# A change to a kernel

A Trainium2 kernel in raw Bass. Each change is traced through the code before it is run; then its result is given, and at the end why.

## The inputs

From the reference program:

~~~python
kernel_name = 'mk_seq_postln_d1_jaxref_r4_c0add1'
_drawn_inputs = setup_inputs
def setup_inputs(seed: int=0):
    np.random.seed(seed)
    _w = jnp.asarray
    def _L0_attn_setup():
        import jax, jax.numpy as jnp
        import numpy as np
        HIDDEN = 256
        STATE = 16
        BATCH = 4
        SEQ = 1024
        LN_EPS = 1e-05
        key = jax.random.key(seed)
        k_x, k_a, k_b, k_c, k_d = jax.random.split(key, 5)
        x = jax.random.normal(k_x, (BATCH, SEQ, HIDDEN), dtype=jnp.float32)
        A = jax.random.normal(k_a, (STATE, STATE), dtype=jnp.float32) * 0.1
        B = jax.random.normal(k_b, (STATE, HIDDEN), dtype=jnp.float32) * 0.1
        C = jax.random.normal(k_c, (HIDDEN, STATE), dtype=jnp.float32) * 0.1
        D = jax.random.normal(k_d, (HIDDEN, HIDDEN), dtype=jnp.float32) * 0.1
        gamma = jnp.ones((HIDDEN,), dtype=jnp.float32)
        beta = jnp.zeros((HIDDEN,), dtype=jnp.float32)
        return {'x': x, 'A': A, 'B': B, 'C': C, 'D': D, 'gamma': gamma, 'beta': beta}
    _L0_attn_in = _L0_attn_setup()
    def _L0_ffn_setup():
        import jax, jax.numpy as jnp
        import numpy as np
        BLOCK = 16
        _GRID = jnp.array([0.0, 0.5, 1.0, 1.5, 2.0, 3.0, 4.0, 6.0], dtype=jnp.float32)
        _MID = jnp.array([0.25, 0.75, 1.25, 1.75, 2.5, 3.5, 5.0], dtype=jnp.float32)
        def fp4_quant_dequant(x):
            shape = x.shape
            xb = x.reshape(shape[:-1] + (shape[-1] // BLOCK, BLOCK))
            scale = jnp.max(jnp.abs(xb), axis=-1, keepdims=True) / 6.0
            scale = jnp.maximum(scale, jnp.float32(1e-12))
            xn = xb / scale
            idx = jnp.searchsorted(_MID, jnp.abs(xn))
            q = _GRID[idx] * jnp.sign(xn) * scale
            return q.reshape(shape)
        def fp4_linear(x, w):
            xq = fp4_quant_dequant(x)
            wq = fp4_quant_dequant(w)
            return jnp.einsum('bsk,nk->bsn', xq, wq)
        key = jax.random.key(seed)
        k1, k2, k3, k4 = jax.random.split(key, 4)
        H, I = (256, 704)
        x = jax.random.normal(k1, (4, 1024, H), dtype=jnp.float32)
        w_gate = jax.random.normal(k2, (I, H), dtype=jnp.float32) * 0.02
        w_up = jax.random.normal(k3, (I, H), dtype=jnp.float32) * 0.02
        w_down = jax.random.normal(k4, (H, I), dtype=jnp.float32) * 0.02
        return {'x': x, 'w_gate': w_gate, 'w_up': w_up, 'w_down': w_down}
    _L0_ffn_in = _L0_ffn_setup()
    _d = {'L0_attn_x': _L0_attn_in['x'], 'L0_attn_A': _L0_attn_in['A'], 'L0_attn_B': _L0_attn_in['B'], 'L0_attn_C': _L0_attn_in['C'], 'L0_attn_D': _L0_attn_in['D'], 'L0_attn_gamma': _L0_attn_in['gamma'], 'L0_attn_beta': _L0_attn_in['beta'], 'L0_ffn_w_gate': _L0_ffn_in['w_gate'], 'L0_ffn_w_up': _L0_ffn_in['w_up'], 'L0_ffn_w_down': _L0_ffn_in['w_down']}
    _x0 = _d['L0_attn_x']
    _d['L0_attn_x'] = jax.random.normal(jax.random.fold_in(jax.random.key(seed), 1), (4, 2048, 256), dtype=_x0.dtype)
    del _x0
    return _d
def setup_inputs(seed=0):
    import zlib
    import numpy as np
    out = dict(_drawn_inputs(seed))
    spreads = {'L0_attn_gamma': (1.0, 0.2), 'L0_attn_beta': (0.0, 0.1)}
    factors = {}
    for name, (base, spread) in spreads.items():
        noise = np.random.default_rng([zlib.crc32(name.encode()), seed]).standard_normal(out[name].shape)
        drawn = base * np.exp(spread * noise) if base else spread * noise
        out[name] = jnp.asarray(drawn.astype(out[name].dtype))
    for name, factor in factors.items():
        out[name] = (out[name] * factor).astype(out[name].dtype)
    return out
~~~

## The kernel

This version passes the check below. Parts that the changes do not touch are left out, as marked.

~~~python
from contextlib import ExitStack
import concourse.bass as bass
from concourse import mybir
F32 = mybir.dt.float32
F32R = mybir.dt.float32r
ALU = mybir.AluOpType
ACT = mybir.ActivationFunctionType
AX_X = mybir.AxisListType.X
P = 128
CHUNK = 8
SUPER = 8
BLOCK = 16
# ... lines 13 to 18 left out
def ssm_fp4_ffn(nc, x, A, B, C, D, gamma, beta, w_gate, w_up, w_down, out):
    BATCH, SEQ, H = x.shape
    N = A.shape[0]
    FF = w_gate.shape[0]
    KH = H // P
    HALVES = BATCH * SEQ // (P * CHUNK)
    TILES = HALVES * CHUNK
    CHUNKS = BATCH * SEQ // CHUNK
# ... lines 27 to 33 left out
    PAIRS = CHUNKS // 512
    BPP = BATCH // PAIRS
    HB = H // BLOCK
    FB = FF // BLOCK
    FH = FF // 2
    GU = 2 * FF
# ... lines 40 to 42 left out
    assert CHUNK * N == P and SUPER == CHUNK and SUPERS == P and H == 2 * P and FF == 704 and PAIRS == 2 and 2 * GU // P == 22
    WG_ROWS = GU // P
    W_COLS = WG_ROWS * H + KH * FF
    W_PIECES = [(0, 3 * H), (3 * H, 3 * H), (6 * H, 3 * H), (9 * H, 2 * H),
                (WG_ROWS * H, FF), (WG_ROWS * H + FF, FF)]
    W_GROUPS = [(0, "gu", 0, 2), (1, "gu", 2, 2), (1, "gu", 4, 2), (2, "gu", 6, 2), (2, "gu", 8, 1),
                (3, "gu", 9, 2), (4, "dA", 0, 0), (4, "dB", 0, 0), (5, "dA", 1, 0), (5, "dB", 1, 0)]
    STATES_AFTER = {11: 0, 19: 1}
    GROUPS_FROM = max(STATES_AFTER)
# ... lines 52 to 59 stand in the diff
            return ctx.enter_context(nc.sbuf_tensor(name, shape, dt))
        def bank(name):
            return ctx.enter_context(nc.psum_tensor(name, [P, 512], F32))
        def sem(name):
            return ctx.enter_context(nc.semaphore(name))
        ident = sb("ident", [P, P])
        negIdent = sb("negIdent", [P, P], F32R)
        neg_half = sb("neg_half", [P, 1])
# ... lines 68 to 74 stand in the diff
        wdHi = sb("wdHi", [P, NKD, H], F32R)
        wdLo = sb("wdLo", [P, NKD, H], F32R)
        xT = sb("xT", [P, CHUNK, KH, CHUNKS])
        statesHi = sb("statesHi", [P, CHUNKS], F32R)
        statesLo = sb("statesLo", [P, CHUNKS], F32R)
        dRaw = sb("dRaw", [P, KH, H])
        cRaw = sb("cRaw", [P, KH, N])
        aRaw = sb("aRaw", [N, N])
        bRaw = sb("bRaw", [N, H])
        csum = sb("csum", [P, 4])
        power = sb("power", [N, 2 * SQUARES, N])
        qRev = sb("qRev", [N, CHUNK + 1, N])
        gPad = sb("gPad", [P, KH, 2 * P - N])
# ... lines 88 to 97 left out
        def view(width):
            at = used[0]
            used[0] += width
            assert used[0] <= 2 * W_COLS + 2 * CHUNK * H
            return scratch[:, at:at + width]
        hx = view(2 * FF).rearrange("p (b k) -> p b k", b=2)
        hm = view(2 * FF).rearrange("p (b k) -> p b k", b=2)
        silu = view(2 * FF).rearrange("p (b k) -> p b k", b=2)
        x1 = view(CHUNK * H).rearrange("p (b k) -> p b k", b=CHUNK)
        xq = view(2 * H).rearrange("p (b k) -> p b k", b=2)
        xm = view(2 * H).rearrange("p (b k) -> p b k", b=2)
        x1p = view(RING * H).rearrange("p (b k) -> p b k", b=RING)
        xb = view(RING * H).rearrange("p (b k) -> p b k", b=RING)
        junk = view(H)
        xtHi = sb("xtHi", [P, 2, KH, P], F32R)
        xtLo = sb("xtLo", [P, 2, KH, P], F32R)
        htHi = sb("htHi", [P, 2, NKD, P], F32R)
# ... lines 115 to 120 stand in the diff
        xTile = view(RING * H).rearrange("p (b k) -> p b k", b=RING)
        outTile = view(RING * H).rearrange("p (b k) -> p b k", b=RING)
        ms1 = sb("ms1", [P, CHUNK]); ve1t = sb("ve1t", [P, CHUNK]); rs1 = sb("rs1", [P, CHUNK])
        sum2 = sb("sum2", [P, CHUNK]); nm2t = sb("nm2t", [P, CHUNK]); ss2 = sb("ss2", [P, CHUNK])
        ve2t = sb("ve2t", [P, CHUNK]); rs2 = sb("rs2", [P, CHUNK])
# ... lines 126 to 139 stand in the diff
        s_wload = [sem(f"s_wload{q}") for q in range(4)]
        s_xload = [sem("s_xload0"), sem("s_xload1")]
        s_const = sem("s_const"); s_qpad0 = sem("s_qpad0"); s_qpad = sem("s_qpad"); s_cstack = sem("s_cstack")
        s_dT = sem("s_dT"); s_dDone = sem("s_dDone")
        s_pw = sem("s_pw"); s_pwc = sem("s_pwc"); s_g = sem("s_g"); s_gc = sem("s_gc")
        s_xt = sem("s_xt"); s_xtc = sem("s_xtc")
        s_loc = sem("s_loc"); s_last = sem("s_last"); s_neg = sem("s_neg")
        s_link = [sem("s_link0"), sem("s_link1")]; s_linkc = [sem("s_linkc0"), sem("s_linkc1")]
        s_st_ps = sem("s_st_ps"); s_sthi = sem("s_sthi"); s_states = sem("s_states")
# ... lines 149 to 156 stand in the diff
        s_x1 = sem("s_x1"); s_amx = sem("s_amx"); s_xnx = sem("s_xnx"); s_mx = sem("s_mx")
        s_gx = sem("s_gx"); s_qx = sem("s_qx"); s_tx = sem("s_tx"); s_xhi = sem("s_xhi"); s_xlo = sem("s_xlo")
        s_gate = [sem("s_gate0"), sem("s_gate1")]; s_up = [sem("s_up0"), sem("s_up1")]
        s_silu = [sem("s_silu0"), sem("s_silu1")]; s_h = [sem("s_h0"), sem("s_h1")]
        s_amh = sem("s_amh"); s_xnh = sem("s_xnh"); s_mh = sem("s_mh"); s_gh = sem("s_gh"); s_qh = sem("s_qh")
        s_ta = sem("s_ta"); s_tb = sem("s_tb"); s_hia = sem("s_hia"); s_hib = sem("s_hib")
        s_loa = sem("s_loa"); s_lob = sem("s_lob"); s_dn = sem("s_dn")
        s_r = sem("s_r"); s_nm3 = sem("s_nm3"); s_sq3 = sem("s_sq3"); s_ve3 = sem("s_ve3")
        s_pow3 = sem("s_pow3"); s_out = sem("s_out")
        s_sub = sem("s_sub"); s_xam = sem("s_xam"); s_xsc = sem("s_xsc"); s_xsum = sem("s_xsum")
        s_ham = sem("s_ham"); s_hsc = sem("s_hsc"); s_hsum = sem("s_hsum")
        s_dve = sem("s_dve")
        s_act = sem("s_act")
# ... lines 170 to 177 left out
        def run(eng, ops, after={}):
            last = max(lag for _, lag in ops)
            def step(h, i, inside):
                for op, lag in ops:
                    if inside or 0 <= CHUNK * h + i - lag < TILES:
                        op(h, i - lag)
            for h in range(PEELED):
                for i in range(CHUNK):
                    step(h, i, False)
                    for extra in after.get(CHUNK * h + i, ()):
                        extra()
            with eng.Fori(PEELED, HALVES) as h:
                for i in range(CHUNK):
                    step(h, i, True)
            for i in range(last):
                step(HALVES, i, False)
        def done(h, m):
            return h * CHUNK + (m + 1)
        def done_dma(h, m):
            return h * (16 * CHUNK // RING) + 16 * (m // RING + 1)
        def w_target(g, low):
            _, what, k, n = W_GROUPS[g]
# ... lines 200 to 207 left out
        def as_f32(ap):
            return ap.bitcast(F32)
        SPP = SUPERS // PAIRS
        def last_chunks(p, c):
            cols = fLast[:, p * SPP * SUPER:(p + 1) * SPP * SUPER]
# ... lines 213 to 217 left out
        def _(sp):
# ... lines 219 to 237 left out
            sp.dma_start(wg[0:part, full, :], w_gate[full * P:FF, :]).then_inc(s_wload[1], 16)
            sp.dma_start(wg[part:P, full, :], w_up[0:P - part, :]).then_inc(s_wload[1], 16)
            load_x(2)
            sp.dma_start(wg[:, full + 1:WG_ROWS, :],
                         w_up[P - part:FF, :].rearrange("(r p) k -> p r k", p=P)).then_inc(s_wload[2], 16)
            load_x(3)
            sp.dma_start(wX[:, WG_ROWS * H:].rearrange("p (r k) -> p r k", k=FF),
                         w_down.rearrange("(r p) k -> p r k", p=P)).then_inc(s_wload[3], 16)
            sp.dma_start(gamma_b[:, :], gamma.unsqueeze(0).to_broadcast([P, H])).then_inc(s_bcast, 16)
            sp.dma_start(beta_b[:, :], beta.unsqueeze(0).to_broadcast([P, H])).then_inc(s_bcast, 16)
            sp.wait_ge(s_dDone, 2)
            for q, part_ in enumerate((cHi, cLo, cHi)):
                sp.dma_start(as_f32(cStack[N * q:N * q + N, :]), as_f32(part_)).then_inc(s_cstack, 16)
            sp.wait_ge(s_qpad0, 1)
            sp.wait_ge(s_gc, KH)
            for c in range(SUPER):
                r = SUPER - 1 - c
                sp.dma_start(qPad[N * r:N * r + N, c // 4, c % 4, :],
                             qRev[:, 0:CHUNK, :].rearrange("p a n -> p (a n)")).then_inc(s_qpad, 16)
            for h in range(4, HALVES):
                load_x(h)
# ... lines 259 to 265 stand in the diff
                rows = slice(N * (CHUNK - 1 - j), N * (CHUNK - j))
                for q, part_ in enumerate((statesHi, statesHi, statesLo)):
                    sp.dma_start(as_f32(stTile[N * q:N * q + N, r, :]), as_f32(part_[rows, cols])).then_inc(s_ld[r], 16)
            sp.wait_ge(s_xtc, 4)
            for tile in range(RING):
                load_columns(0, tile)
            sp.wait_ge(s_states, 1)
            load_states(0, 0)
            sp.wait_ge(s_xt, 4 * HALVES)
            sp.wait_ge(s_wlo, len(W_GROUPS))
            def load(h, m):
                j, r = m % CHUNK, m % RING
                tile = h * CHUNK + m
                if not isinstance(tile, int) or tile >= RING:
                    sp.wait_ge(s_y, done(h, m - RING))
                    sp.wait_ge(s_xb, done(h, m - RING))
                    load_columns(h, m)
                if isinstance(tile, int) and tile == PEELED * CHUNK - 1:
                    sp.wait_ge(s_states, PAIRS)
# ... lines 285 to 295 left out
        def _(pool):
# ... lines 297 to 325 left out
            def add_beta(h, m):
                r = m % RING
                pool.wait_ge(s_ldx[r], done_dma(h, m))
                nc.gpsimd.tensor_tensor(xb[:, r, :], xTile[:, r, :], beta_b[:, :], ALU.add).then_inc(s_xb, 1)
# ... lines 330 to 335 left out
            def x_norm(h, m):
                pool.wait_ge(s_amx, done(h, m))
                nc.gpsimd.tensor_tensor(blocks(xq[:, m % 2, :]), blocks(x1[:, m % CHUNK, :]),
                                        each_block(xRc[:, m % 4, :], HB), ALU.mult).then_inc(s_xnx, 1)
            def x_scale(h, m):
                pool.wait_ge(s_gx, done(h, m))
                nc.gpsimd.tensor_tensor(blocks(xm[:, m % 2, :]), blocks(xm[:, m % 2, :]),
                                        each_block(xSc[:, m % 4, :], HB), ALU.mult).then_inc(s_qx, 1)
            def h_norm(h, m):
                pool.wait_ge(s_amh, done(h, m))
                nc.gpsimd.tensor_tensor(blocks(hx[:, m % 2, :]), blocks(hx[:, m % 2, :]),
                                        each_block(hRc[:, m % 4, :], FB), ALU.mult).then_inc(s_xnh, 1)
            def h_scale(h, m):
# ... lines 349 to 354 stand in the diff
                pool.wait_ge(s_pow3, done(h, m))
                nc.gpsimd.tensor_scalar(outTile[:, r, :], x1[:, j, :], nm3t[:, j:j + 1], rs3[:, j:j + 1],
                                        ALU.add, ALU.mult).then_inc(s_out, 1)
            pow1 = rstd(ve1t, rs1, s_ve1, s_pow1)
            pow2 = rstd(ve2t, rs2, s_ve2, s_pow2)
            pow3_alone = rstd(ve3t, rs3, s_ve3, s_pow3)
            def pow3(h, m):
                tile = h * CHUNK + m
# ... lines 363 to 370 stand in the diff
                act.wait_ge(s_pw, k)
                nc.scalar.copy(dst, up[0][0:N, cols[0]:cols[1]].rearrange("p (a n) -> p a n", n=N)).then_inc(s_pwc, 1)
            def powers(e):
# ... lines 374 to 384 left out
            def g_copy():
                for c in range(KH):
                    act.wait_ge(s_g, c + 1)
                    nc.scalar.copy(gPad[:, c, 0:P], gate[c][:, 0:P]).then_inc(s_gc, 1)
            act.wait_ge(s_small, 64)
            act.wait_ge(s_const, 2)
            nc.scalar.copy(power[:, 0, :], aRaw[:, :]).then_inc(s_pwc, 1)
# ... lines 392 to 427 left out
            def mean_square(h, m):
# ... lines 429 to 445 left out
            def spread(buf, ring, mean, dst, ready, signal):
                def op(h, m):
                    j = m % CHUNK
                    act.wait_ge(ready, done(h, m))
                    nc.scalar.activation(junk, buf[:, m % ring, :], ACT.Square, bias=mean[:, j:j + 1],
                                         accum_out=dst[:, j:j + 1]).then_inc(signal, 1)
                return op
# ... lines 453 to 458 stand in the diff
            def silu_half(a):
                def op(h, m):
                    act.wait_ge(s_gate[a], done(h, m))
                    nc.scalar.activation(silu[:, m % 2, a * FH:(a + 1) * FH], gate[a][:, 0:FH],
                                         ACT.Silu).then_inc(s_silu[a], 1)
                return op
            def h_abs(h, m):
                act.wait_ge(s_xnh, done(h, m))
                nc.scalar.activation(hm[:, m % 2, :], hx[:, m % 2, :], ACT.Abs, scale=MAGIC).then_inc(s_mh, 1)
            def h_hi_a(h, m):
                act.wait_ge(s_ta, done(h, m))
                nc.scalar.copy(htHi[:, m % 2, 0:KDA, :].rearrange("p c k -> p (c k)"), ta[:, :]).then_inc(s_hia, 1)
            def h_hi_b(h, m):
                act.wait_ge(s_tb, done(h, m))
                nc.scalar.copy(htHi[0:96, m % 2, KDA:, :].rearrange("p c k -> p (c k)"),
                               tb[0:96, 0:2 * P]).then_inc(s_hib, 1)
            def h_lo_b(h, m):
                act.wait_ge(s_sub, done(h, m))
                nc.scalar.copy(htLo[0:96, m % 2, KDA:, :].rearrange("p c k -> p (c k)"),
                               tb[0:96, 0:2 * P]).then_inc(s_lob, 1)
            ve1 = plus_eps(ms1, ve1t, 1.0, s_sq1, s_ve1)
            ve2 = plus_eps(ss2, ve2t, 1.0 / H, s_sq2, s_ve2)
            ve3 = plus_eps(ss3, ve3t, 1.0 / H, s_sq3, s_ve3)
            nm2 = neg_mean(sum2, nm2t, s_x1p, s_nm2)
# ... lines 483 to 491 stand in the diff
            def own(ins):
                dve_own[0] += 1
                ins.then_inc(s_dve, 1)
                dve.wait_ge(s_dve, dve_own[0])
            dve.wait_ge(s_const, 2)
            nc.vector.tensor_scalar(negIdent[:, :], ident[:, :], -1.0, None, ALU.mult).then_inc(s_neg, 1)
            dve.wait_ge(s_dT, 1)
# ... lines 499 to 506 stand in the diff
            own(nc.vector.tensor_scalar(csum[0:N, 1:2], csum[0:N, 0:1], -1.0 / H, None, ALU.mult))
            own(nc.vector.tensor_scalar(cHi, ta[0:N, 0:H], csum[0:N, 1:2], None, ALU.add))
            nc.vector.scalar_tensor_tensor(out=cLo, in0=ta[0:N, 0:H], scalar=csum[0:N, 1:2], in1=as_f32(cHi),
                                           op0=ALU.add, op1=ALU.subtract).then_inc(s_dDone, 1)
            def w_scales(k):
# ... lines 512 to 514 left out
                for q, (first, count) in enumerate(((0, 1), (1, 3), (2, 1), (4, 1))):
                    if k == first:
                        dve.wait_ge(s_wload[q], 16 * count)
                own(nc.vector.tensor_reduce(am, blocks(wX[:, at:at + n]), AX_X, ALU.max, apply_absolute_value=True))
                nc.vector.tensor_scalar(sc, am, SIXTH, MIN_SCALE, ALU.mult, ALU.max)
                own(nc.vector.tensor_scalar(up_, am, SIXTH_UP, MIN_SCALE, ALU.mult, ALU.max))
# ... lines 521 to 528 left out
            def w_lo(g):
                dve.wait_ge(s_whi, g + 1)
                hi, _ = w_target(g, 0)
                dst, src = w_target(g, 1)
                nc.vector.tensor_tensor(dst, src, as_f32(hi), ALU.subtract).then_inc(s_wlo, 1)
            def link(p, k):
                bank_ = chainBank[p]
                ent = enter[:, p * SPP:(p + 1) * SPP]
                mine = carry[:, p * BPP:(p + 1) * BPP, :]
                dve.wait_ge(s_link[p], k + 1)
                if k == 0:
                    ins = nc.vector.tensor_copy(ent, bank_[:, 0:SPP])
                elif k == 1:
                    dve.wait_ge(s_last, p + 1)
                    ins = nc.vector.tensor_tensor(mine[:, :, 1:], by_batch(bank_[0:N, 0:SPP]),
                                                  last_chunks(p, SUPER - 1), ALU.add)
                elif k < ROUNDS + 2:
                    d = 2 ** (k - 2)
                    ins = nc.vector.tensor_tensor(mine[:, :, 1 + d:], mine[:, :, 1 + d:],
                                                  by_batch(bank_[0:N, 0:SPP])[:, :, 0:SPB - d], ALU.add)
                else:
                    ins = nc.vector.tensor_tensor(ent, ent, bank_[:, 0:SPP], ALU.add)
                ins.then_inc(s_linkc[p], 1)
            def states_lo(p):
                dve.wait_ge(s_sthi, p + 1)
                cols = slice(p * 512, (p + 1) * 512)
                nc.vector.tensor_tensor(statesLo[:, cols], fBank[p][:, :], as_f32(statesHi[:, cols]),
                                        ALU.subtract).then_inc(s_states, 1)
# ... lines 557 to 561 left out
            for u in range(GROUPS_FROM, 4 * HALVES):
                if u - GROUPS_FROM < len(W_GROUPS):
                    w_lo(u - GROUPS_FROM)
                if 0 <= u - CHAIN_FROM < LINKS - 1:
                    link(0, u - CHAIN_FROM)
            states_lo(0)
            dve.wait_ge(s_bcast, 32)
            def scale_gamma(h, m):
                j, r = m % CHUNK, m % RING
                dve.wait_ge(s_pow1, done(h, m))
                nc.vector.scalar_tensor_tensor(out=x1p[:, r, :], in0=yb[:, 0:H], scalar=rs1[:, j:j + 1],
                                               in1=gamma_b[:, :], op0=ALU.mult, op1=ALU.mult).then_inc(s_u, 1)
            def add_x(h, m):
                j, r = m % CHUNK, m % RING
                dve.wait_ge(s_xb, done(h, m))
                dve.wait_ge(s_u, done(h, m))
# ... lines 578 to 588 stand in the diff
                                        apply_absolute_value=True).then_inc(s_xam, 1)
            def x_scale(h, m):
                dve.wait_ge(s_xam, done(h, m))
                nc.vector.tensor_scalar(xSc[:, m % 4, :], xAm[:, m % 4, :], SIXTH, MIN_SCALE, ALU.mult,
                                        ALU.max).then_inc(s_xsc, 1)
            def x_recip(h, m):
                dve.wait_ge(s_xsc, done(h, m))
                nc.vector.reciprocal(xRc[:, m % 4, :], xSc[:, m % 4, :]).then_inc(s_amx, 1)
            def x_sum(h, m):
                v, mg = xq[:, m % 2, :], xm[:, m % 2, :]
                dve.wait_ge(s_mx, done(h, m))
                nc.vector.scalar_tensor_tensor(out=v, in0=mg, scalar=LEAST, in1=v, op0=ALU.max,
                                               op1=ALU.add).then_inc(s_xsum, 1)
            def x_grid(h, m):
                v, mg = xq[:, m % 2, :], xm[:, m % 2, :]
                dve.wait_ge(s_xsum, done(h, m))
                nc.vector.scalar_tensor_tensor(out=mg, in0=mg, scalar=LEAST, in1=v, op0=ALU.max,
                                               op1=ALU.subtract, reverse1=True).then_inc(s_gx, 1)
            def x_lo(h, m):
# ... lines 608 to 611 left out
            def times_up(a):
                def op(h, m):
                    cols = slice(a * FH, (a + 1) * FH)
                    dve.wait_ge(s_silu[a], done(h, m))
                    dve.wait_ge(s_up[a], done(h, m))
                    nc.vector.tensor_tensor(hx[:, m % 2, cols], silu[:, m % 2, cols], up[a][:, 0:FH],
                                            ALU.mult).then_inc(s_h[a], 1)
                return op
            def h_max(h, m):
# ... lines 621 to 624 left out
            def h_scale(h, m):
# ... lines 626 to 628 left out
            def h_recip(h, m):
                dve.wait_ge(s_hsc, done(h, m))
                nc.vector.reciprocal(hRc[:, m % 4, :], hSc[:, m % 4, :]).then_inc(s_amh, 1)
            def h_sum(h, m):
                v, mg = hx[:, m % 2, :], hm[:, m % 2, :]
                dve.wait_ge(s_mh, done(h, m))
                nc.vector.scalar_tensor_tensor(out=v, in0=mg, scalar=LEAST, in1=v, op0=ALU.max,
                                               op1=ALU.add).then_inc(s_hsum, 1)
            def h_grid(h, m):
                v, mg = hx[:, m % 2, :], hm[:, m % 2, :]
                dve.wait_ge(s_hsum, done(h, m))
                nc.vector.scalar_tensor_tensor(out=mg, in0=mg, scalar=LEAST, in1=v, op0=ALU.max,
                                               op1=ALU.subtract, reverse1=True).then_inc(s_gh, 1)
            def h_lo_a(h, m):
                dve.wait_ge(s_hia, done(h, m))
                nc.vector.tensor_tensor(htLo[:, m % 2, 0:KDA, :].rearrange("p c k -> p (c k)"), ta[:, :],
                                        as_f32(htHi[:, m % 2, 0:KDA, :]).rearrange("p c k -> p (c k)"),
                                        ALU.subtract).then_inc(s_loa, 1)
            def add_x1(h, m):
                j = m % CHUNK
                dve.wait_ge(s_dn, done(h, m))
# ... lines 650 to 660 stand in the diff
            pe.wait_ge(s_const, 2)
            for c in range(KH):
                for k in range(KH):
                    ins = nc.tensor.transpose(db[:, c * H + k * P:c * H + (k + 1) * P],
                                              dRaw[:, k, c * P:(c + 1) * P], ident[:, :])
            ins.then_inc(s_dT, 1)
            for k in range(KH):
                ins = nc.tensor.transpose(ta[0:N, k * P:(k + 1) * P], cRaw[:, k, :], ident[:, :])
            ins.then_inc(s_dT, 1)
# ... lines 670 to 674 left out
            def powers(e):
                pe.wait_ge(s_pwc, copies[0])
                if e == 0:
                    nc.tensor.transpose(up[0][0:N, 0:N], aRaw[:, :], ident[0:N, 0:N]).then_inc(s_pw, 1)
# ... lines 679 to 681 left out
                ins = nc.tensor.matmul(up[0][0:N, N:2 * N], pw(e - 1), pwT(e - 1), start=True, stop=True)
# ... lines 683 to 685 left out
                if e <= LOG_C + LOG_S:
                    rev, e0 = (qRev, e) if e <= LOG_C else (sRev, e - LOG_C)
                    n_new = 2 ** (e0 - 1)
                    ins = nc.tensor.matmul(up[0][0:N, 2 * N:(2 + n_new) * N], pw(e - 1),
# ... lines 690 to 699 left out
            def x_transposes(u):
# ... lines 701 to 705 left out
                to = [yb, up[1]][u % 2]
                for q in range(2 * KH):
                    ins = nc.tensor.transpose(to[:, q * P:(q + 1) * P],
                                              xRaw[:, h % 2, (t * KH + q) * P:(t * KH + q + 1) * P], ident[:, :])
                ins.then_inc(s_xt, 1)
            def w_transposes(g):
# ... lines 712 to 715 left out
                to = wbanks[g % 3]
                if what == "gu":
                    for q in range(n * KH):
                        at = k * H + q * P
                        ins = nc.tensor.transpose(to[:, q * P:(q + 1) * P], wM[:, at:at + P], ident[:, :])
                else:
                    for q, (row, rows) in enumerate(KD[:KDA] if what == "dA" else KD[KDA:]):
# ... lines 723 to 738 stand in the diff
                to = chainBank[p]
                mine = carry[:, p * BPP:(p + 1) * BPP, :]
                if k == 0:
                    pe.wait_ge(s_last, p + 1)
                    pe.wait_ge(s_pwc, copies[0])
                    for c in range(SUPER - 1):
                        ins = nc.tensor.matmul(to[:, 0:SPP], flat(sRev[:, 2 + c:2 + c + SUPER, :]), last_chunks(p, c),
                                               start=(c == 0), stop=(c == SUPER - 2))
                    ins.then_inc(s_link[p], 1)
                    return
                pe.wait_ge(s_linkc[p], k)
                if k == 1:
                    nc.tensor.matmul(to[0:N, 0:SPP], pwT(LOG_C), enter[0:N, p * SPP:(p + 1) * SPP],
                                     start=True, stop=True).then_inc(s_link[p], 1)
                elif k < ROUNDS + 2:
                    nc.tensor.matmul(to[0:N, 0:SPP], pwT(LOG_C + LOG_S + k - 2), mine[:, :, 1:],
                                     start=True, stop=True).then_inc(s_link[p], 1)
                elif k == ROUNDS + 2:
                    nc.tensor.matmul(to[:, 0:SPP], flat(sRev[:, 1:1 + SUPER, :]), mine[:, :, 0:SPB],
                                     start=True, stop=True).then_inc(s_link[p], 1)
                else:
                    pe.wait_ge(s_qpad, 16 * SUPER)
                    cols = fBank[p][:, :].rearrange("p (s c) -> p s c", c=SUPER)
                    for c in range(SUPER):
                        ins = nc.tensor.matmul(cols[:, :, c], qPad[:, c // 4, c % 4, :], enter[:, p * SPP:(p + 1) * SPP],
                                               start=False, stop=True, skip_group_check=True)
                    ins.then_inc(s_st_ps, 1)
            for u in range(4 * HALVES):
# ... lines 767 to 771 left out
                if u in STATES_AFTER:
                    chunk_states(STATES_AFTER[u])
                if u == GROUPS_FROM:
                    pe.wait_ge(s_dDone, 2)
                if 0 <= u - GROUPS_FROM < len(W_GROUPS):
# ... lines 777 to 801 stand in the diff
                if not isinstance(tile, int) or tile >= 3:
                    pe.wait_ge(s_lob, done(h, m - 3))
                elif tile >= 1:
                    pe.wait_ge(s_xlo, done(h, m - 1))
                for c in range(KH):
                    ins = nc.tensor.transpose(tb[:, c * P:(c + 1) * P], xm[:, m % 2, c * P:(c + 1) * P], ident[:, :])
                ins.then_inc(s_tx, 1)
            def ffn_up(banks, weights_at, ready, signal, a):
                def op(h, m):
                    tile = h * CHUNK + m
                    cols = slice(weights_at + a * FH, weights_at + (a + 1) * FH)
                    pe.wait_ge(s_xlo, done(h, m))
                    if not isinstance(tile, int) or tile >= 1:
                        pe.wait_ge(ready[a], done(h, m - 1))
                    split_products(banks[a][:, 0:FH],
                                   [((xtHi[:, m % 2, c, :], xtLo[:, m % 2, c, :]),
                                     (wguHi[:, c, cols], wguLo[:, c, cols])) for c in range(KH)]).then_inc(signal[a], 1)
                return op
            def h_turn_a(h, m):
# ... lines 821 to 826 left out
                for q, (row, rows) in enumerate(KD[:KDA]):
                    ins = nc.tensor.transpose(ta[0:rows, q * P:(q + 1) * P], hm[:, m % 2, row:row + rows], ident[:, :])
                ins.then_inc(s_ta, 1)
            def h_turn_b(h, m):
# ... lines 831 to 837 left out
                for q, (row, rows) in enumerate(KD[KDA:]):
                    ins = nc.tensor.matmul(tb[0:rows, q * P:(q + 1) * P], hm[:, m % 2, row:row + rows], ident[:, :],
                                           is_transpose=True, start=(q == 0), stop=True, skip_group_check=True)
                ins.then_inc(s_tb, 1)
            def h_minus_hi(h, m):
                pe.wait_ge(s_hib, done(h, m))
                nc.tensor.matmul(tb[0:96, 0:2 * P], negIdent[0:96, 0:96],
                                 htHi[0:96, m % 2, KDA:, :].rearrange("p c k -> p (c k)"),
                                 start=False, stop=True, skip_group_check=True).then_inc(s_sub, 1)
            def ffn_down(h, m):
# ... lines 848 to 852 left out
                else:
                    pe.wait_ge(s_states, PAIRS)
                split_products(db[:, 0:H],
# ... lines 856 to 867 stand in the diff
_OUTS = [((4, 2048, 256), 'float32')]
def kernel(**inputs):
    import numpy as _np
# ... lines 871 to 886 left out
~~~

## The check

Each version is built for the chip and then run in the instruction-level simulator with its race detector on. The run must end, and the outputs must be finite and agree with the reference within bounds. A version can fail by a data race, a semaphore race, a deadlock, NaN or inf, wrong values, a read of memory that it has not written, or a refusal by the build. The simulator fills memory that was never written with NaN and refuses most reads of bytes that still belong to an earlier tile.

## Change 1, to the kernel above

~~~diff
--- before.py
+++ after.py
@@ -52,8 +52,9 @@
     CHAIN_FROM = GROUPS_FROM + 2
     LINKS = ROUNDS + 4
     ABS_AFTER = {9: (0,), 11: (1, 2), 15: (3,), 19: (4, 5)}
-    FILL_STATES = {-1: (2,), 0: (3,)}
-    FILL_CHAIN = {1: (0, 1, 2), 2: (3, 4, 5, 6, 7), 3: (8,)}
+    PART_FROM = 4 * (HALVES - KH)
+    FILL_STATES = {-1: range(0, 4), 0: range(4, CHUNK)}
+    FILL_CHAIN = {1: (0, 1, 2, 3), 2: (4, 5, 6, 7), 3: (8,)}
     RING = 4
     with ExitStack() as ctx:
         def sb(name, shape, dt=F32):
@@ -68,7 +69,8 @@
         eps = sb("eps", [P, 1])
         gamma_b = sb("gamma_b", [P, H])
         beta_b = sb("beta_b", [P, H])
-        dT = sb("dT", [P, KH, H])
+        dHi = sb("dHi", [P, KH, H], F32R)
+        dLo = sb("dLo", [P, KH, H], F32R)
         cStack = sb("cStack", [3 * N, H], F32R)
         wguHi = sb("wguHi", [P, KH, GU], F32R)
         wguLo = sb("wguLo", [P, KH, GU], F32R)
@@ -115,6 +117,8 @@
         htLo = sb("htLo", [P, 2, NKD, P], F32R)
         xtTile = sb("xtTile", [P, RING, KH, P])
         stTile = sb("stTile", [3 * N, RING, P], F32R)
+        tHi = sb("tHi", [P, 2, KH, P], F32R)
+        tLo = sb("tLo", [P, 2, KH, P], F32R)
         qPad = htHi[:, :, 0:SUPER // 2, :].bitcast(F32)
         cHi = xtHi[0:N, 0, :, :].rearrange("p c k -> p (c k)")
         cLo = xtLo[0:N, 0, :, :].rearrange("p c k -> p (c k)")
@@ -126,14 +130,14 @@
         sum3 = sb("sum3", [P, CHUNK]); nm3t = sb("nm3t", [P, CHUNK]); ss3 = sb("ss3", [P, CHUNK])
         ve3t = sb("ve3t", [P, CHUNK]); rs3 = sb("rs3", [P, CHUNK])
         xAm = sb("xAm", [P, 4, HB]); xSc = sb("xSc", [P, 4, HB]); xRc = sb("xRc", [P, 4, HB])
-        hAm = sb("hAm", [P, 4, FB]); hSc = sb("hSc", [P, 4, FB]); hRc = sb("hRc", [P, 4, FB])
+        hAm, hSc, hRc = (view(4 * FB).rearrange("p (b k) -> p b k", b=4) for _ in range(3))
         gate = [bank("gate0"), bank("gate1")]
         up = [bank("up0"), bank("up1")]
         yb = bank("yb")
         db = bank("db")
         ta = bank("ta")
         tb = bank("tb")
-        wbanks = [ta, tb, db]
+        wbanks = [ta, tb, gate[1]]
         fBank = [gate[0], db]
         chainBank = [up[0], ta]
         s_small = sem("s_small"); s_bcast = sem("s_bcast")
@@ -149,8 +153,10 @@
         s_wam = sem("s_wam"); s_wxn = sem("s_wxn"); s_wm = sem("s_wm"); s_wg = sem("s_wg")
         s_wq = sem("s_wq"); s_wt = sem("s_wt"); s_whi = sem("s_whi"); s_wlo = sem("s_wlo")
         s_ld = [sem(f"s_ld{r}") for r in range(RING)]
+        s_ldt = [sem(f"s_ldt{r}") for r in range(RING)]
         s_ldx = [sem(f"s_ldx{r}") for r in range(RING)]
         s_st = [sem(f"s_st{r}") for r in range(RING)]
+        s_thi = sem("s_thi"); s_tlo = sem("s_tlo")
         s_y = sem("s_y"); s_sq1 = sem("s_sq1"); s_ve1 = sem("s_ve1"); s_pow1 = sem("s_pow1")
         s_u = sem("s_u"); s_xb = sem("s_xb"); s_x1p = sem("s_x1p")
         s_nm2 = sem("s_nm2"); s_sq2 = sem("s_sq2"); s_ve2 = sem("s_ve2"); s_pow2 = sem("s_pow2")
@@ -259,7 +265,7 @@
             def load_columns(h, m):
                 j, r = m % CHUNK, m % RING
                 cols = bass.ds((h + m // CHUNK) * P, P)
-                sp.dma_start(xtTile[:, r, :, :], xT[:, j, :, cols]).then_inc(s_ld[r], 16)
+                sp.dma_start(xtTile[:, r, :, :], xT[:, j, :, cols]).then_inc(s_ldt[r], 16)
             def load_states(h, m):
                 j, r = m % CHUNK, m % RING
                 cols = bass.ds((h + m // CHUNK) * P, P)
@@ -349,6 +355,12 @@
                 pool.wait_ge(s_gh, done(h, m))
                 nc.gpsimd.tensor_tensor(blocks(hm[:, m % 2, :]), blocks(hm[:, m % 2, :]),
                                         each_block(hSc[:, m % 4, :], FB), ALU.mult).then_inc(s_qh, 1)
+            def norm2(h, m):
+                j, r = m % CHUNK, m % RING
+                pool.wait_ge(s_bcast, 32)
+                pool.wait_ge(s_pow2, done(h, m))
+                nc.gpsimd.tensor_scalar(x1[:, j, :], x1p[:, r, :], nm2t[:, j:j + 1], rs2[:, j:j + 1],
+                                        ALU.add, ALU.mult).then_inc(s_x1, 1)
             def norm3(h, m):
                 j, r = m % CHUNK, m % RING
                 pool.wait_ge(s_bcast, 32)
@@ -363,8 +375,8 @@
                 if not isinstance(tile, int) or tile >= RING:
                     pool.wait_ge(s_st[m % RING], done_dma(h, m - RING))
                 pow3_alone(h, m)
-            run(pool, [(pow3, 6), (add_beta, 0), (x_scale, 2), (norm3, 6), (pow2, 1), (h_scale, 4), (pow1, 0),
-                       (x_norm, 1), (h_norm, 3)])
+            run(pool, [(norm2, 2), (h_scale, 5), (pow1, 1), (x_norm, 2), (h_norm, 4), (pow3, 6), (x_scale, 2),
+                      (add_beta, 0), (norm3, 6), (pow2, 1)])
         @block.scalar
         def _(act):
             def power_copy(k, dst, cols):
@@ -453,6 +465,10 @@
             def x_abs(h, m):
                 act.wait_ge(s_xnx, done(h, m))
                 nc.scalar.activation(xm[:, m % 2, :], xq[:, m % 2, :], ACT.Abs, scale=MAGIC).then_inc(s_mx, 1)
+            def t_hi(h, m):
+                r = m % RING
+                act.wait_ge(s_ldt[r], done_dma(h, m))
+                nc.scalar.copy(tHi[:, m % 2, :, :], xtTile[:, r, :, :]).then_inc(s_thi, 1)
             def x_hi(h, m):
                 act.wait_ge(s_tx, done(h, m))
                 nc.scalar.copy(xtHi[:, m % 2, :, :].rearrange("p c k -> p (c k)"), tb[:, 0:H]).then_inc(s_xhi, 1)
@@ -483,9 +499,9 @@
             nm3 = neg_mean(sum3, nm3t, s_r, s_nm3)
             sq2 = spread(x1p, RING, nm2t, ss2, s_nm2, s_sq2)
             sq3 = spread(x1, CHUNK, nm3t, ss3, s_nm3, s_sq3)
-            run(act, [(h_lo_b, 6), (sq2, 2), (ve2, 2), (x_hi, 3), (mean_square, 1), (ve1, 1), (silu_half(0), 3),
-                      (h_hi_a, 5), (nm3, 6), (x_abs, 2), (sq3, 6), (h_hi_b, 5), (ve3, 6), (nm2, 1), (h_abs, 4),
-                      (silu_half(1), 3)],
+            run(act, [(h_lo_b, 6), (nm2, 2), (silu_half(1), 4), (sq2, 2), (ve2, 2), (x_hi, 3),
+                      (mean_square, 1), (ve1, 1), (t_hi, 0), (silu_half(0), 3), (nm3, 6), (h_hi_a, 5),
+                      (x_abs, 2), (sq3, 6), (ve3, 6), (h_hi_b, 5), (h_abs, 4)],
                 {1: (lambda: last_states(1),), 4: (lambda: states_hi(1),)})
         @block.vector
         def _(dve):
@@ -499,8 +515,10 @@
             own(nc.vector.tensor_reduce(csum[:, 0:KH], db[:, :].rearrange("p (c k) -> p c k", c=KH), AX_X, ALU.add))
             own(nc.vector.tensor_scalar(csum[:, KH:2 * KH], csum[:, 0:KH], -1.0 / H, None, ALU.mult))
             for c in range(KH):
-                ins = nc.vector.tensor_scalar(dT[:, c, :], db[:, c * H:(c + 1) * H], csum[:, KH + c:KH + c + 1],
-                                              None, ALU.add)
+                bias = csum[:, KH + c:KH + c + 1]
+                own(nc.vector.tensor_scalar(dHi[:, c, :], db[:, c * H:(c + 1) * H], bias, None, ALU.add))
+                ins = nc.vector.scalar_tensor_tensor(out=dLo[:, c, :], in0=db[:, c * H:(c + 1) * H], scalar=bias,
+                                                     in1=as_f32(dHi[:, c, :]), op0=ALU.add, op1=ALU.subtract)
             ins.then_inc(s_dDone, 1)
             dve.wait_ge(s_dT, 2)
             own(nc.vector.tensor_reduce(csum[0:N, 0:1], ta[0:N, 0:H], AX_X, ALU.add))
@@ -578,11 +596,10 @@
                 nc.vector.scalar_tensor_tensor(out=x1p[:, r, :], in0=x1p[:, r, :], scalar=1.0, in1=xb[:, r, :],
                                                op0=ALU.mult, op1=ALU.add,
                                                accum_out=sum2[:, j:j + 1]).then_inc(s_x1p, 1)
-            def norm2(h, m):
-                j, r = m % CHUNK, m % RING
-                dve.wait_ge(s_pow2, done(h, m))
-                nc.vector.tensor_scalar(x1[:, j, :], x1p[:, r, :], nm2t[:, j:j + 1], rs2[:, j:j + 1],
-                                        ALU.add, ALU.mult).then_inc(s_x1, 1)
+            def t_lo(h, m):
+                dve.wait_ge(s_thi, done(h, m))
+                nc.vector.tensor_tensor(tLo[:, m % 2, :, :], xtTile[:, m % RING, :, :], as_f32(tHi[:, m % 2, :, :]),
+                                        ALU.subtract).then_inc(s_tlo, 1)
             def x_max(h, m):
                 dve.wait_ge(s_x1, done(h, m))
                 nc.vector.tensor_reduce(xAm[:, m % 4, :], blocks(x1[:, m % CHUNK, :]), AX_X, ALU.max,
@@ -650,11 +667,11 @@
                 nc.vector.scalar_tensor_tensor(out=x1[:, j, :], in0=db[:, 0:H], scalar=1.0, in1=x1[:, j, :],
                                                op0=ALU.mult, op1=ALU.add,
                                                accum_out=sum3[:, j:j + 1]).then_inc(s_r, 1)
-            run(dve, [(h_max, 3), (x_scale, 1), (h_scale, 3), (x_recip, 1), (h_recip, 3), (add_x1, 5), (scale_gamma, 0),
-                      (add_x, 0), (x_sum, 1), (times_up(0), 2), (x_grid, 1), (h_lo_a, 4), (h_sum, 3), (times_up(1), 2),
-                      (h_grid, 3), (norm2, 0), (x_lo, 1), (x_max, 0)],
-                {**{step_ - 1: [lambda k=k: link(1, k) for k in ks if k < LINKS - 1] for step_, ks in FILL_CHAIN.items()},
-                 max(FILL_CHAIN): [lambda: states_lo(1)]})
+            run(dve, [(x_max, 2), (h_scale, 4), (x_scale, 2), (add_x1, 6), (x_recip, 2), (h_recip, 4),
+                      (scale_gamma, 1), (t_lo, 0), (add_x, 1), (x_sum, 2), (times_up(0), 3), (x_grid, 2),
+                      (h_lo_a, 5), (h_sum, 4), (times_up(1), 3), (h_grid, 4), (x_lo, 2), (h_max, 3)],
+                {**{step_: [lambda k=k: link(1, k) for k in ks if k < LINKS - 1] for step_, ks in FILL_CHAIN.items()},
+                 max(FILL_CHAIN) + 1: [lambda: states_lo(1)]})
         @block.tensor
         def _(pe):
             pe.wait_ge(s_small, 64)
@@ -723,16 +740,17 @@
                         at = WG_ROWS * H + k * FF + row
                         ins = nc.tensor.transpose(to[0:rows, q * P:(q + 1) * P], wM[:, at:at + rows], ident[:, :])
                 ins.then_inc(s_wt, 1)
-            def chunk_states(b):
+            def chunk_states(b, positions=range(CHUNK)):
                 pe.wait_ge(s_gc, KH)
                 pe.wait_ge(s_xtc, 4 * KH * (b + 1))
-                for t in range(CHUNK):
+                for t in positions:
                     for c in range(KH):
                         ins = nc.tensor.matmul(fBank[b // BPP][:, b % BPP * CPB:(b % BPP + 1) * CPB],
                                                gPad[:, c, N * t:N * t + P], xT[:, t, c, b * CPB:(b + 1) * CPB],
-                                               start=(b % BPP == 0 and t == 0 and c == 0), stop=(t == CHUNK - 1 and c == KH - 1),
-                                               skip_group_check=True)
-                ins.then_inc(s_loc, 1)
+                                               start=(b % BPP == 0 and t == 0 and c == 0),
+                                               stop=(t == CHUNK - 1 and c == KH - 1), skip_group_check=True)
+                if CHUNK - 1 in positions:
+                    ins.then_inc(s_loc, 1)
             def flat(ap):
                 return ap.rearrange("p a n -> p (a n)")
             def link(p, k):
@@ -777,25 +795,28 @@
                     w_transposes(u - GROUPS_FROM)
                 if 0 <= u - CHAIN_FROM < LINKS:
                     link(0, u - CHAIN_FROM)
+                if 0 <= u - PART_FROM < CHUNK:
+                    chunk_states(2, (u - PART_FROM,))
             pe.wait_ge(s_xtc, 4 * HALVES)
             pe.wait_ge(s_states, 1)
             pe.wait_ge(s_wlo, len(W_GROUPS))
             pe.wait_ge(s_cstack, 48)
             pe.wait_ge(s_neg, 1)
-            def split_products(to, terms):
+            def split_products(to, terms, first=True):
                 passes = [(l, r) for (lh, ll), (rh, rl) in terms for l, r in ((lh, rh), (lh, rl), (ll, rh))]
                 for q, (l, r) in enumerate(passes):
-                    ins = nc.tensor.matmul(to, l, r, start=(q == 0), stop=(q == len(passes) - 1))
+                    ins = nc.tensor.matmul(to, l, r, start=(first and q == 0), stop=(q == len(passes) - 1))
                 return ins
             def layer(h, m):
                 r = m % RING
                 tile = h * CHUNK + m
-                pe.wait_ge(s_ld[r], 4 * done_dma(h, m))
+                pe.wait_ge(s_tlo, done(h, m))
+                pe.wait_ge(s_ld[r], 3 * done_dma(h, m))
                 if not isinstance(tile, int) or tile >= 1:
                     pe.wait_ge(s_u, done(h, m - 1))
-                for c in range(KH):
-                    nc.tensor.matmul(yb[:, 0:H], xtTile[:, r, c, :], dT[:, c, :], start=(c == 0), stop=False)
-                nc.tensor.matmul(yb[:, 0:H], stTile[:, r, :], cStack[:, :], start=False, stop=True).then_inc(s_y, 1)
+                nc.tensor.matmul(yb[:, 0:H], stTile[:, r, :], cStack[:, :], start=True, stop=False)
+                split_products(yb[:, 0:H], [((tHi[:, m % 2, c, :], tLo[:, m % 2, c, :]), (dHi[:, c, :], dLo[:, c, :]))
+                                            for c in range(KH)], first=False).then_inc(s_y, 1)
             def x_turn(h, m):
                 tile = h * CHUNK + m
                 pe.wait_ge(s_qx, done(h, m))
@@ -856,12 +877,11 @@
                                [((htHi[0:rows, m % 2, q, :], htLo[0:rows, m % 2, q, :]),
                                  (wdHi[0:rows, q, :], wdLo[0:rows, q, :])) for q, (_, rows) in enumerate(KD)]
                                ).then_inc(s_dn, 1)
-            for b in FILL_STATES[-1]:
-                chunk_states(b)
-            run(pe, [(ffn_up(gate, 0, s_silu, s_gate, 1), 3), (ffn_up(up, FF, s_h, s_up, 1), 3), (h_minus_hi, 5),
-                     (layer, 0), (x_turn, 2), (ffn_down, 5), (ffn_up(gate, 0, s_silu, s_gate, 0), 2), (h_turn_a, 4),
-                     (h_turn_b, 4), (ffn_up(up, FF, s_h, s_up, 0), 2)],
-                {step_: [*(lambda b=b: chunk_states(b) for b in FILL_STATES.get(step_, ())),
+            chunk_states(BATCH - 1, FILL_STATES[-1])
+            run(pe, [(ffn_down, 6), (ffn_up(gate, 0, s_silu, s_gate, 0), 3), (h_turn_a, 5), (h_turn_b, 5),
+                      (ffn_up(up, FF, s_h, s_up, 0), 3), (ffn_up(gate, 0, s_silu, s_gate, 1), 3),
+                      (h_minus_hi, 5), (ffn_up(up, FF, s_h, s_up, 1), 3), (layer, 0), (x_turn, 2)],
+                {step_: [*(lambda ts=ts: chunk_states(BATCH - 1, ts) for ts in (FILL_STATES.get(step_),) if ts),
                          *(lambda k=k: link(1, k) for k in FILL_CHAIN.get(step_, ()))] for step_ in range(CHUNK)})
 _INS = ['L0_attn_x', 'L0_attn_A', 'L0_attn_B', 'L0_attn_C', 'L0_attn_D', 'L0_attn_gamma', 'L0_attn_beta',
         'L0_ffn_w_gate', 'L0_ffn_w_up', 'L0_ffn_w_down']
~~~

### Trace

1. The diff in order.
- Constants: `PART_FROM`, `FILL_STATES`, `FILL_CHAIN` reschedule the batch 2 and 3 states and the pair 1 chain.
- `dT` becomes `dHi`, `dLo`; new `tHi`, `tLo` (two slots each).
- `hAm`, `hSc`, `hRc` move into `scratch`.
- `wbanks[2]` changes from `db` to `gate[1]`.
- New `s_ldt`, `s_thi`, `s_tlo`; `load_columns` signals `s_ldt[r]`.
- `norm2` moves from the vector engine to Pool; Pool, ACT, DVE and PE orders and lags change.
- New `t_hi` (ACT) and `t_lo` (DVE); D is split into two parts on DVE.
- `chunk_states` takes positions and runs batch 2 at the end of the prologue.
- `layer` starts with `stTile` and adds six split products.

2. Constants. HALVES = 8192/1024 = 8, KH = 2, CHUNKS = 1024, PAIRS = 2, BPP = 2. PART_FROM = 24, so u = 24..31 give positions 0..7. The chain's last k is 8, with LINKS = 9 implied by `FILL_CHAIN` and `k < LINKS - 1`.

3. Is `db` free at u = 24? DVE's last prologue reads of `db` are in the `dLo` loop, whose last instruction gives `s_dDone`. PE does `pe.wait_ge(s_dDone, 2)` at u = 19. The weight transposes no longer use `db`. Batch 2 needs `s_xtc` at 4·2·3 = 24, which are units 0..23, transposed before. The copy loop is left out, but those units need nothing from PE after u = 24 in the printed lines.

4. Accumulation in `db`. Only b = 2, t = 0, c = 0 has start, which clears the bank's bits as the Trainium skill's PSUM page describes. Batch 3 writes columns 256..511 with start False and finds clear bits, so it overwrites first and then adds. No other start reaches `db` before `ffn_down`. `s_loc` fires only for the position set with 7, once per batch: u = 31, then after step 0.

5. `gate[1]` as a weight bank. First use is g = 2 at u = 21. `g_copy` reads it earlier, and `chunk_states(0)` at u = 11 waits `s_gc >= KH`. Afterwards `ffn_up` writes it at step 3, past `pe.wait_ge(s_wlo, len(W_GROUPS))`. The reuse waits within the ring are left out and go by `g % 3`.

6. Scratch. W_COLS = 11·256 + 1408 = 4224; the limit is 8448 + 4096 = 12544 words. Views: 3·1408 + 2048 + 512 + 512 + 1024 + 1024 + 256 = 9600; `xTile` and `outTile` bring 11648; 3·4·44 = 528 brings 12176. The assertion holds for the printed views. The old data under the tail belongs to the prologue; `h_max(0)` depends on the `ffn_up` products, issued on PE after the prologue transposes.

7. SBUF growth: `dHi`/`dLo` +2048, `tHi`/`tLo` +4096, the h scales −2112, so about +4 KiB per partition. The large printed tensors come near 200 KB: `xT` 65536, `scratch` 50176 if it has exactly 12544 words, weights 34816, `htHi`/`htLo` 12288, states 8192. Left-out allocations prevent a total against 208 KiB. This remains an open risk.

8. `tHi` reuse: can `t_hi(m)` overwrite what `layer(m-2)` reads? Its own wait is only `s_ldt`. On ACT, `(mean_square, 1), (ve1, 1), (t_hi, 0)` puts `mean_square(m-1)` first. Its wait lines are left out, but it squares the output of `layer(m-1)`, and PE matmuls complete in program order, so `layer(m-2)` is done. `t_lo(m)` follows through `s_thi`. `t_lo(m-2)` is done because `layer(m-2)` waited `s_tlo`.

9. `xtTile` reuse: `load(m)` waits `s_y` for m−4, and that layer waited `s_tlo`; both readers are finished. Counts: `s_ldt[r]` gains 16 per tile, `done_dma(0,0) = 16`, `done_dma(1,4) = 64`, the fourth load of slot 0. `s_ld[r]` keeps three state DMAs, matching `3 * done_dma`.

10. `layer` arithmetic: `stTile` matmul start=True, then `first=False` for all six, last stop=True. All operands are F32R. `dHi`, `dLo` reproduce centred D through the `own` wait between them; dropping lo·lo is small.

11. `norm2` on Pool reads SBUF only. `s_pow2` is waited, behind `ve2`, `sq2`, `nm2`, `s_x1p`. `x1` slot m%8 was last read by `norm3(m-8)` on Pool at step m−2. `x1p` slot reuse at `scale_gamma(m+4)` follows `x_max(m)` on DVE, which waited `s_x1`. `sq2(m)` precedes `ve1(m+4)` on ACT, hence `s_pow1`.

12. Does the order deadlock? Pool ends step 1 in `pow2(0)`, which needs `ve2(0)`, ACT step 2, which needs `add_x(0)`, DVE step 1; on Pool that needs only `pow1(0)` and `xb(0)`, which come earlier. DVE step 2 ends in `x_lo(0)`, which needs `x_hi(0)`, ACT step 3, behind `nm2(1)`; `add_x(1)` comes before `x_lo(0)`. `x_turn(0)` is at PE step 2, fed by Pool `x_scale(0)` after `x_grid(0)`. No cycle.

13. Middle trip, step n = 20. `times_up(1)` of 17 needs `silu_half(1)` of 17, ACT step 21 second, after `h_lo_b(15)` and `nm2(19)`. `h_lo_b(15)` needs `h_minus_hi(15)`, PE step 20; `add_x(19)` is earlier in DVE step 20. PE `x_turn(18)` waits `s_lob` of 15, same ACT start. Pool `pow3(14)` needs `ve3(14)`, from `add_x1(14)` and `ffn_down(14)`, both first-half work of step 20. It closes.

14. Chain fill. PE links 0..3 after step 1 meet DVE links 0..3 after step 1; 4..7 after step 2 likewise; link 8 after step 3 waits `s_linkc[1] >= 8`, given after DVE step 2. `states_hi(1)` is after ACT step 4, `states_lo(1)` after DVE step 4. `ffn_down(0)` at step 6 waits `s_states`. `load` of the last peeled tile waits for the same signal; if PEELED is 1, steps up to 4 do not need tile 7. PEELED is left out.

15. Aliases and rings. `qPad` lies in `htHi`; `h_hi_a(0)` follows `h_turn_a(0)`, PE step 5, after link 8. `ta` is free since link 8 waited for link 7's read. `tb`: `h_turn_b(m)` still falls between `x_turn(m+2)` and `x_turn(m+3)`, which waits `s_lob(m)`, so the unchanged waits fit. `htHi` slot: `ffn_down(m-2)` at PE step m+4 precedes `h_turn_a(m)` at m+5. `hm`: `h_hi_a` and `h_hi_b` of m−2 precede `h_abs(m)` on ACT. `silu`: `up(m-1)` waits `s_h(m-2)` before `gate(m)`.

16. Tail: tile 63 has its lag 6 work at step 69 = 8·8 + 5, within `range(6)`. Store waits are left out, but `norm3` and `add_beta` keep their lags.

17. Weighing: no fault is established. The riskiest new access is the `tHi` rewrite, closed by `mean_square(m-1)` ahead of `t_hi(m)` on ACT. SBUF space is the main residue. The forecast is a pass.

Verdict before the run: it passes the check (chance of passing: 77 in 100).

### Result

The version passed the check.

## Why change 1 passed

A near version deadlocked:

~~~text
DeadlockException: Deadlock detected!
simulate(): machine quiescent with 23 timeline(s) still parked — deadlock:
  core 0 I-124: parked on SemWait { wait: SyncWait { sync_type: semaphore, id: 156, ant_name: Some("s_y"), wait_mode: sem_ge_imm, wait_value: Some(2), wait_reg: None }, receive_overhead_ns: 0 }
  core 0 I-1321: parked on SemWait { wait: SyncWait { sync_type: semaphore, id: 156, ant_name: Some("s_y"), wait_mode: sem_ge_imm, wait_value: Some(2), wait_reg: None }, receive_overhead_ns: 8 }
[cut]
~~~

From that version to this one (the hunks that bear on the fault; 5 others are left out):

~~~diff
--- before.py
+++ after.py
@@ -53,6 +53,7 @@
     LINKS = ROUNDS + 4
     ABS_AFTER = {9: (0,), 11: (1, 2), 15: (3,), 19: (4, 5)}
-    FILL_STATES = {-1: (2,), 0: (3,)}
-    FILL_CHAIN = {1: (0, 1, 2), 2: (3, 4, 5, 6, 7), 3: (8,)}
+    PART_FROM = 4 * (HALVES - KH)
+    FILL_STATES = {-1: range(0, 4), 0: range(4, CHUNK)}
+    FILL_CHAIN = {1: (0, 1, 2, 3), 2: (4, 5, 6, 7), 3: (8,)}
     RING = 4
     with ExitStack() as ctx:
@@ -667,9 +668,9 @@
                                                op0=ALU.mult, op1=ALU.add,
                                                accum_out=sum3[:, j:j + 1]).then_inc(s_r, 1)
-            run(dve, [(h_max, 3), (x_scale, 1), (h_scale, 3), (x_recip, 1), (h_recip, 3), (t_lo, 0), (add_x1, 5), (scale_gamma, 0),
-                      (add_x, 0), (x_sum, 1), (times_up(0), 2), (x_grid, 1), (h_lo_a, 4), (h_sum, 3), (times_up(1), 2),
-                      (h_grid, 3), (x_lo, 1), (x_max, 0)],
-                {**{step_ - 1: [lambda k=k: link(1, k) for k in ks if k < LINKS - 1] for step_, ks in FILL_CHAIN.items()},
-                 max(FILL_CHAIN): [lambda: states_lo(1)]})
+            run(dve, [(x_max, 2), (h_scale, 4), (x_scale, 2), (add_x1, 6), (x_recip, 2), (h_recip, 4),
+                      (scale_gamma, 1), (t_lo, 0), (add_x, 1), (x_sum, 2), (times_up(0), 3), (x_grid, 2),
+                      (h_lo_a, 5), (h_sum, 4), (times_up(1), 3), (h_grid, 4), (x_lo, 2), (h_max, 3)],
+                {**{step_: [lambda k=k: link(1, k) for k in ks if k < LINKS - 1] for step_, ks in FILL_CHAIN.items()},
+                 max(FILL_CHAIN) + 1: [lambda: states_lo(1)]})
         @block.tensor
         def _(pe):
@@ -874,10 +878,9 @@
                                  (wdHi[0:rows, q, :], wdLo[0:rows, q, :])) for q, (_, rows) in enumerate(KD)]
                                ).then_inc(s_dn, 1)
-            for b in FILL_STATES[-1]:
-                chunk_states(b)
-            run(pe, [(ffn_up(gate, 0, s_silu, s_gate, 1), 3), (ffn_up(up, FF, s_h, s_up, 1), 3), (h_minus_hi, 5),
-                     (layer, 0), (x_turn, 2), (ffn_down, 5), (ffn_up(gate, 0, s_silu, s_gate, 0), 2), (h_turn_a, 4),
-                     (h_turn_b, 4), (ffn_up(up, FF, s_h, s_up, 0), 2)],
-                {step_: [*(lambda b=b: chunk_states(b) for b in FILL_STATES.get(step_, ())),
+            chunk_states(BATCH - 1, FILL_STATES[-1])
+            run(pe, [(ffn_down, 6), (ffn_up(gate, 0, s_silu, s_gate, 0), 3), (h_turn_a, 5), (h_turn_b, 5),
+                      (ffn_up(up, FF, s_h, s_up, 0), 3), (ffn_up(gate, 0, s_silu, s_gate, 1), 3),
+                      (h_minus_hi, 5), (ffn_up(up, FF, s_h, s_up, 1), 3), (layer, 0), (x_turn, 2)],
+                {step_: [*(lambda ts=ts: chunk_states(BATCH - 1, ts) for ts in (FILL_STATES.get(step_),) if ts),
                          *(lambda k=k: link(1, k) for k in FILL_CHAIN.get(step_, ()))] for step_ in range(CHUNK)})
 _INS = ['L0_attn_x', 'L0_attn_A', 'L0_attn_B', 'L0_attn_C', 'L0_attn_D', 'L0_attn_gamma', 'L0_attn_beta',
~~~

The easiest place to break is the chain fill between PE and DVE. `layer(1)` has the wait `pe.wait_ge(s_tlo, done(h, m))`, value 2, so it needs `t_lo(1)`, which DVE issues in its step 1. PE sends the first `link(1, 0)` only after its step 1, so after `layer(1)`. DVE must therefore not wait for that link before `t_lo(1)`. The new line `{**{step_: [lambda k=k: link(1, k) ...` places DVE links 0 to 3 after DVE step 1, and (`t_lo`, 0) comes earlier in that step.

The near version kept `step_ - 1`: after DVE step 0 it ran `link(1, 0)`, whose `dve.wait_ge(s_link[p], k + 1)` needs a PE link issued after `layer(1)`. `layer(1)` needed `t_lo(1)`, which stood behind that wait. That is a cycle. The message shows waits for `s_y` at 2, the increment of `layer(1)`; likely `mean_square(1)` is one of the parked instructions, but the pair is not named.

The kernel before the change also used `step_ - 1`. It had no `t_lo`: `layer(1)` waited for loads and `s_u` of tile 0, given in DVE step 0. The rule is in the code's in-order streams and semaphore waits. No chip run is shown.

The trace in hindsight. The forecast was right. Step 14 decided it by matching PE links 0..3 with DVE links 0..3 after step 1, but neither it nor step 12 tied those links to `t_lo(1)` and `layer(1)`; step 17 ranked the `tHi` rewrite highest instead.

Step 13 is false at "ACT step 21 second": `h_lo_b` and `nm2` precede `silu_half(1)`, so it is third. Step 7 is false at "come near 200 KB": the tensors it lists total 171,008 bytes.

The pass settles the open space doubt of step 7 and the PEELED doubt of step 14 for this build. Steps 3, 5, 7, 8, 14 and 16 rested partly on left-out lines.

To carry over. When a reordering adds a vector operation that the matmul engine's per-tile step must wait for, check that any handshake placed between steps on the vector queue whose matmul-engine half is issued after that per-tile step stands after that operation, by walking both queues through the first steps.
